# A change to a kernel

A Trainium2 kernel in raw Bass. Each change is traced through the code before it is run; then its result is given, and at the end why.

## The inputs

From the reference program:

~~~python
kernel_name = 'mk_conv_seq_d4_conv_nhwc512_r4_6b8c22'
~~~

The reference program's inputs, by name, type and shape:

~~~text
x: float32 [8, 16, 16, 128]
L0_conv_gn_gamma: float32 [128]
L0_conv_gn_beta: float32 [128]
L0_conv_wq: float32 [128, 128]
L0_conv_bq: float32 [128]
L0_conv_wk: float32 [128, 128]
L0_conv_bk: float32 [128]
L0_conv_wv: float32 [128, 128]
L0_conv_bv: float32 [128]
L1_conv_Wq: float32 [128, 16]
L1_conv_bq: float32 [16]
L1_conv_Wk: float32 [128, 16]
L1_conv_bk: float32 [16]
L1_conv_Wv: float32 [128, 128]
L1_conv_bv: float32 [128]
L1_conv_gamma: float32 [1]
L2_conv_Wb: float32 [128, 16]
L2_conv_Wc: float32 [128, 16]
L2_conv_Wd: float32 [128, 128]
L2_conv_gamma: float32 [1]
L3_conv_w_q: float32 [128, 128]
L3_conv_b_q: float32 [128]
L3_conv_w_k: float32 [128, 128]
L3_conv_b_k: float32 [128]
L3_conv_w_v: float32 [128, 128]
L3_conv_b_v: float32 [128]
L3_conv_w_o: float32 [128, 128]
L3_conv_b_o: float32 [128]
~~~

## The kernel

This version passes the check below. Parts that the changes do not touch are left out, as marked.

~~~python
import numpy as np
import concourse.bass as bass
from concourse import mybir
from contextlib import ExitStack
IMAGES, SIDE, C = 8, 16, 128
TOK = SIDE * SIDE
TILES = TOK // 128
GROUPS = 16
GN_EPS = 1e-3
DQK = C // 8
HEADS, DH = 8, 16
PSIDE = SIDE // 2
PTOK = PSIDE * PSIDE
# ... lines 14 to 22 stand in the diff
BIG = float(2 ** 100)
def constants():
    n = np.full(PSIDE, 3.0)
    n[-1] = 2.0
    f = {"ident": np.eye(128), "group_avg": np.kron(np.eye(GROUPS), np.full((C // GROUPS,) * 2, 0.5 * GROUPS / C)),
         "inv_count": np.broadcast_to((1.0 / np.outer(n, n)).reshape(1, PTOK), (128, PTOK))}
    left, right = np.zeros((128, 128)), np.zeros((128, TILES * STRIP))
    rows = np.kron(np.eye(STRIP // SIDE), np.ones((1, SIDE)))
    left[:MASK_ROWS - 1], left[MASK_ROWS - 1] = np.tile(rows, STRIPS), 1.0
    right[:MASK_ROWS - 1], right[MASK_ROWS - 1] = np.tile(rows, TILES) * BIG, -BIG
    b = {"mask_left": left, "mask_right": right}
    return {k: v.astype(np.float32) for k, v in f.items()}, {k: v.astype(np.float32) for k, v in b.items()}
def arrange(i):
    def column(v):
        out = np.zeros((128, 1), np.float32)
        out[:v.shape[0], 0] = v
# ... lines 39 to 65 stand in the diff
    ALU, ACT, AX = mybir.AluOpType, mybir.ActivationFunctionType, mybir.AxisListType
    x_v = x.rearrange("b (t a) w c -> (a w) b t c", t=TILES)
    out_v = out.rearrange("b (t a) w c -> b (a w) t c", t=TILES)
    ctx = ExitStack()
    with ctx:
        def sb(name, shape, dt=f32):
            return ctx.enter_context(nc.sbuf_tensor(name, shape, dt))
        def sem(name):
            return ctx.enter_context(nc.semaphore(name))
        CONST_F, CONST_B, W0, W12, W3 = range(5)
        packed = [sb(f"packed{n}", [128, ap.shape[1]], bf16 if n == CONST_B else f32) for n, (ap, _) in enumerate(packs)]
        part = {name: packed[n][:, a:b] for n, (_, where) in enumerate(packs) for name, (a, b) in where.items()}
        ident, group_avg, inv_count = part["ident"], part["group_avg"], part["inv_count"]
        mask_l, mask_r = part["mask_left"][0:MASK_ROWS, :], part["mask_right"][0:MASK_ROWS, :]
        x_all = sb("x_all", [128, IMAGES, TILES, C])
        x_in = [x_all[:, g] for g in range(IMAGES)]
        xT = [sb(f"xT{g}", [128, TOK]) for g in range(IMAGES)]
        qT = [sb(f"qT{g}", [128, 2, TOK]) for g in range(IMAGES)]
        v = [sb(f"v{g}", [128, TILES, C]) for g in range(IMAGES)]
        prob = [sb(f"prob{g}", [128, TILES, 512]) for g in range(IMAGES)]
        probT = [sb(f"probT{g}", [128, TILES, 512]) for g in range(IMAGES)]
        negmax = [sb(f"negmax{g}", [128, TILES, HEADS]) for g in range(IMAGES)]
        total = [sb(f"total{g}", [128, TILES]) for g in range(IMAGES)]
        inv = [sb(f"inv{g}", [128, TILES, HEADS]) for g in range(IMAGES)]
        stats = sb("stats", [128, IMAGES, 2, 3])
        means = sb("means", [128, IMAGES])
        spread = sb("spread", [128, IMAGES, 2])
        scale_gn, shift_gn = sb("scale_gn", [128, IMAGES]), sb("shift_gn", [128, IMAGES])
# ... lines 94 to 143 stand in the diff
        s_x = [sem(f"x_loaded{g}") for g in range(IMAGES)]
        s_y = sem("y_stored")
        s_warm, s_half, s_zero = sem("warm_up_set"), sem("half_set"), sem("zeros_set")
        s_gated, s_bias = sem("gates_applied"), sem("biases_scaled")
        s_norm, s_moments, s_rstd, s_factors, s_normed = (sem(n) for n in (
# ... lines 149 to 188 stand in the diff
                nc.gpsimd.tensor_tensor(var_gn[:, at], var_gn[:, at], neg_half[:, :], ALU.pow).then_inc(s_rstd, 1)
            pool.wait_ge(s_packed[W12], 16)
            pool.wait_ge(s_packed[W0], 16)
            for w, gate in (("w1v", "gamma1"), ("w2v", "gamma2")):
# ... lines 193 to 216 stand in the diff
                    nc.gpsimd.tensor_tensor(w[:, :, 0:PSIDE - 1], w[:, :, 0:PSIDE - 1], xi[:, :, 2::2], ALU.add)\
                        .then_inc(s_pool, 1)
                    pool.wait_ge(s_pool, first + 2)
                    nc.gpsimd.tensor_tensor(p, w[:, 0::2, :], w[:, 1::2, :], ALU.add).then_inc(s_pool, 1)
                    pool.wait_ge(s_pool, first + 3)
                    nc.gpsimd.tensor_tensor(p[:, 0:PSIDE - 1, :], p[:, 0:PSIDE - 1, :], w[:, 2::2, :], ALU.add).then_inc(s_pool, 1)
                    pool.wait_ge(s_pool, first + 4)
                    nc.gpsimd.tensor_tensor(p, p, view(inv_count, PSIDE), ALU.mult).then_inc(s_pool, 1)
        @block.scalar
        def _(act):
            act.dma_start(packed[CONST_F][:, :], packs[CONST_F][0]).then_inc(s_packed[CONST_F], 16)
            for g in range(2, IMAGES, 4):
                act.dma_start(x_all[:, g:g + 2], x_v[:, g:g + 2]).then_inc(s_x[g], 16)
            act.dma_start(packed[W12][:, :], packs[W12][0]).then_inc(s_packed[W12], 16)
            act.dma_start(packed[CONST_B][:, :], packs[CONST_B][0]).then_inc(s_packed[CONST_B], 16)
            act.dma_start(packed[W3][:, :], packs[W3][0]).then_inc(s_packed[W3], 16)
            def normalise(g):
                act.wait_ge(s_factors, 2 * (g // HALF + 1))
                raw = view(psum("xT", 0, g - g % 2)[:, :], 2)[:, g % 2, :] if g < HALF else xT[g][:, :]
                nc.scalar.activation(xT[g][:, :], raw, ACT.Identity, bias=shift_gn[:, g:g + 1], scale=scale_gn[:, g:g + 1])\
                    .then_inc(*(drained_by("xT", 0, g - 1) if g < HALF and g % 2 else (s_normed, 1)))
            def values(layer, g):
                wait_filled(act, "v", layer, g)
                nc.scalar.activation(v[g][:, :, :], view(psum("v", layer, g)[:, 0:TOK], TILES), ACT.Copy)\
                    .then_inc(*drained_by("v", layer, g))
            def queries_keys(layer, g):
                wait_filled(act, "qk", layer, g)
                for n in range(2 * 2):
                    to, ps = qT[g + n // 2][0:DQK, n % 2, :], psum("qk", layer, g)[STRIP * n:STRIP * n + DQK, 0:TOK]
                    if layer == 1:
                        last = nc.scalar.activation(to, ps, ACT.Relu, bias=part[("bq1", "bk1")[n % 2]][0:DQK])
                    else:
                        last = nc.scalar.activation(to, ps, ACT.Copy)
                last.then_inc(*drained_by("qk", layer, g))
            def exponentials(layer, g):
                keys = keys_of(layer)
                act.wait_ge(s_max, nth("scores", layer, g))
                for t in range(TILES):
# ... lines 255 to 281 stand in the diff
                wait_filled(act, "xT", 0, g)
                for n in range(2):
                    last = nc.scalar.activation(xT[g + n][:, :], view(psum("xT", 0, g)[:, :], 2)[:, n, :], ACT.Copy)
                last.then_inc(*drained_by("xT", 0, g))
            for step, layer, g in sequence:
                if step == "norm":
                    normalise(g)
                if step == "qk" and layer > 0:
# ... lines 290 to 327 stand in the diff
            def link(ins):
                ins.then_inc(s_norm, 1)
                steps[0] += 1
                dve.wait_ge(s_norm, steps[0])
            def moments(g):
                (wait_filled if g < HALF else wait_drained)(dve, "xT", 0, g - g % 2)
                raw = view(psum("xT", 0, g - g % 2)[:, :], 2)[:, g % 2, :] if g < HALF else xT[g][:, :]
                nc.vector.bn_stats(stats[:, g, :, :], raw).then_inc(s_moments, 1)
            def deviations(g):
                at = slice(g, g + HALF)
# ... lines 338 to 345 left out
                nc.vector.tensor_tensor(spread[:, at, :], spread[:, at, :], stats[:, at, :, 2], ALU.add)\
                    .then_inc(*drained_by("group mean", 0, g))
            def variances(g):
                at = slice(g, g + HALF)
                wait_filled(dve, "group var", 0, g)
                nc.vector.tensor_reduce(out=var_gn[:, at], in_=psum("group var", 0, g)[:, 0:2 * HALF].rearrange("p (g h) -> p g h", h=2),
                                        op=ALU.add, axis=AX.X).then_inc(*drained_by("group var", 0, g))
                dve.wait_ge(s_packed[W0], 16)
                link(nc.vector.tensor_scalar(means[:, at], means[:, at], -1.0, part["gn_gamma"], ALU.mult, ALU.mult))
            def factors(g):
                at = slice(g, g + HALF)
# ... lines 357 to 362 left out
                nc.vector.tensor_scalar(part["bq3"], part["bq3"], float(DH) ** -0.5, None, ALU.mult).then_inc(s_bias, 1)
# ... lines 364 to 369 left out
            def maxima(layer, g):
                wait_filled(dve, "scores", layer, g)
                nc.vector.tensor_reduce(out=negmax[g][:, :, 0], in_=view(psum("scores", layer, g)[:, 0:TILES * keys_of(layer)], TILES),
                                        op=ALU.max, axis=AX.X, negate=True).then_inc(s_max, 1)
            def scale_prob(layer, g):
                wait_drained(dve, "scores", layer, g)
                nc.vector.reciprocal(inv[g][:, :, 0], total[g][:, :]).then_inc(s_inv, 1)
                dve.wait_ge(s_inv, nth("scale", layer, g))
                p = prob[g][:, :, 0:TOK]
                nc.vector.tensor_tensor(p, p, inv[g][:, :, 0:1].broadcast_to([128, TILES, TOK]), ALU.mult).then_inc(s_scaled, 1)
            def turn_windows(g):
                wait_drained(dve, "scores", 1, g)
                nc.vector.reciprocal(inv[g][:, :, 0], total[g][:, :]).then_inc(s_turn, 1)
                dve.wait_ge(s_turn, TURN_STEPS * g + 1)
                p = prob[g][:, :, 0:STRIP]
                nc.vector.tensor_tensor(p, p, inv[g][:, :, 0:1].broadcast_to([128, TILES, STRIP]), ALU.mult).then_inc(s_turn, 1)
                dve.wait_ge(s_turn, TURN_STEPS * g + 2)
                dve.wait_ge(s_windows, g + 1)
                for s in range(STRIPS):
                    at = slice(STRIP * s, STRIP * s + STRIP)
                    last = nc.vector.transpose(windows[g][at, :, at], p[at])
                last.then_inc(s_turn, 1)
            def update(layer, g):
                wait_filled(dve, "o", layer, g)
                ps = psum("o", layer, g)[:, 0:TOK]
                if layer < 2:
                    last = nc.vector.scalar_tensor_tensor(out=xT[g][:, :], in0=ps, scalar=part[("bv0", "bv1")[layer]],
                                                          in1=xT[g][:, :], op0=ALU.add, op1=ALU.add)
# ... lines 398 to 420 stand in the diff
            moments(HALF)
            variances(0)
            moments(HALF + 1)
            moments(HALF + 2)
            factors(0)
            moments(HALF + 3)
            deviations(HALF)
            variances(HALF)
            factors(HALF)
            for step, layer, g in sequence:
                if step == "qk" and layer == 0:
# ... lines 432 to 475 stand in the diff
            def averages(kind, g, of):
                mm(begin(kind, 0, g)[:, 0:2 * HALF], group_avg, of, start=True, stop=True).then_inc(*filled_by(kind, 0, g))
            def image_ready(layer, g):
                if layer == 0 and g < HALF and g % 2:
                    wait_drained(pe, "xT", 0, g - 1)
                elif layer == 0:
                    pe.wait_ge(s_normed, g // 2 + 1 if g < HALF else g - HALF // 2 + 1)
                else:
                    wait_drained(pe, "o", layer - 1, g)
            def project(layer, g):
# ... lines 486 to 495 left out
                last.then_inc(*filled_by("qk", layer, g))
            def values(layer, g):
# ... lines 498 to 502 left out
            def score(layer, g):
# ... lines 504 to 508 left out
                for t in range(TILES):
                    at = slice(128 * t, 128 * t + 128)
                    if layer == 1:
                        for s in range(STRIPS):
                            rows = slice(128 * t + STRIP * s, 128 * t + STRIP * s + STRIP)
# ... lines 514 to 517 left out
                last.then_inc(*filled_by("scores", layer, g))
            def turn_prob(layer, g):
                ps = begin("probT", layer, g)
                pe.wait_ge(s_scaled, nth("scale", layer, g))
# ... lines 522 to 524 left out
                last.then_inc(*filled_by("probT", layer, g))
            def apply(layer, g):
# ... lines 527 to 529 left out
                else:
                    wait_drained(pe, "probT", layer, g)
                vals = v[g]
                ps = begin("o", layer, g)
                for k in range(TILES):
                    if layer == 1:
                        last = mm(ps[:, 128 * k:128 * k + 128], vals[:, k, :], windows[g][:, k, :],
                                  start=True, stop=True)
                    else:
# ... lines 539 to 606 stand in the diff
                ps = begin("xT", 0, g)
                for n in range(2 * TILES):
                    last = transpose(ps[:, 128 * n:128 * n + 128], x_in[g + n // TILES][:, n % TILES, :], ident)
                last.then_inc(*filled_by("xT", 0, g))
            def group_means(g):
                pe.wait_ge(s_moments, g + HALF)
# ... lines 613 to 623 left out
            pe.wait_ge(s_packed[CONST_F], 16)
# ... lines 625 to 636 left out
            pe.wait_ge(s_packed[W0], 16)
            for step, layer, g in sequence:
                if step == "qk":
                    project(layer, g)
                if step == "group var":
                    group_variances(g)
                if step == "v":
                    if layer == 1 and g == 0:
# ... lines 645 to 657 stand in the diff
                if step == "kv":
# ... lines 659 to 676 stand in the diff
    import numpy as _np
    import ml_dtypes as _mld
    import concourse.bacc as _bacc
    from concourse import mybir as _mybir
    from concourse.bass_utils import run_bass_kernel_spmd as _run
    nc = _bacc.Bacc("TRN2", target_bir_lowering=False, num_devices=1)
# ... lines 683 to 686 left out
    for n, group in enumerate(groups):
        where, at = {}, 0
# ... lines 689 to 695 left out
        packs.append((nc.dram_tensor(f"in_pack{n}_dram", a.shape, _mybir.dt.from_np(a.dtype), kind="ExternalInput").ap(), where))
# ... lines 697 to 701 left out
~~~

## The check

Each version is built for the chip and then run in the instruction-level simulator with its race detector on. The run must end, and the outputs must be finite and agree with the reference within bounds. A version can fail by a data race, a semaphore race, a deadlock, NaN or inf, wrong values, a read of memory that it has not written, or a refusal by the build. The simulator fills memory that was never written with NaN and refuses most reads of bytes that still belong to an earlier tile.

## Change 1, to the kernel above

~~~diff
--- before.py
+++ after.py
@@ -14,9 +14,11 @@
 HKEY = PTOK // HEADS
 KEYS = HKEY * HEADS
 STRIPS, STRIP = 4, 32
-HALVES = HEADS // STRIPS
-HTOK = TOK // HEADS
-PAIRS = HEADS // 2
+TWO = HEADS // STRIPS
+PAIR = 2
+HEADS2 = PAIR * HEADS
+PAIRS = IMAGES // 2
+FIRST_SCORES = 5
 BANKS = 8
 MASK_ROWS = STRIP // SIDE + 1
 HALF = IMAGES // 2
@@ -39,27 +41,19 @@
         return out
     def everywhere(v):
         return np.broadcast_to(v.reshape(1, -1), (128, v.size))
-    def strips(w):
-        out = np.zeros((w.shape[0], HEADS, STRIP), np.float32)
-        out[:, :, 0:DH] = w.reshape(-1, HEADS, DH)
-        return out.reshape(w.shape[0], HALVES * 128)
-    def pair(k, v):
-        both = np.stack([k.reshape(-1, HEADS, DH), v.reshape(-1, HEADS, DH)], axis=2)
-        return np.repeat(both[:, :, None], STRIPS, axis=2)
     def strip(w):
         return np.concatenate([w, np.zeros((w.shape[0], STRIP - w.shape[1]), np.float32)], axis=1)
-    bq3 = strips(i["L3_conv_b_q"].reshape(1, C)).reshape(HALVES, 128)
-    bkv3 = pair(i["L3_conv_b_k"], i["L3_conv_b_v"]).reshape(HEADS, 128).T
     return [
         {"w0q": i["L0_conv_wq"], "w0k": i["L0_conv_wk"], "w0v": i["L0_conv_wv"],
          "gn_gamma": column(i["L0_conv_gn_gamma"]), "gn_beta": column(i["L0_conv_gn_beta"]),
          "bq0": column(i["L0_conv_bq"]), "bk0": column(i["L0_conv_bk"]), "bv0": column(i["L0_conv_bv"]),
          "bq1": column(i["L1_conv_bq"]), "bk1": column(i["L1_conv_bk"]), "bv1": column(i["L1_conv_bv"]),
-         "gamma1": everywhere(i["L1_conv_gamma"]), "gamma2": everywhere(i["L2_conv_gamma"]), "bq3": bq3.T},
+         "gamma1": everywhere(i["L1_conv_gamma"]), "gamma2": everywhere(i["L2_conv_gamma"]),
+         "bq3": column(i["L3_conv_b_q"])},
         {"w1q": strip(i["L1_conv_Wq"]), "w1k": strip(i["L1_conv_Wk"]), "w1v": i["L1_conv_Wv"],
          "w2q": strip(i["L2_conv_Wb"]), "w2k": strip(i["L2_conv_Wc"]), "w2v": i["L2_conv_Wd"]},
-        {"w3q": strips(i["L3_conv_w_q"]), "w3o": i["L3_conv_w_o"], "bo3": column(i["L3_conv_b_o"]), "bkv3": bkv3,
-         "w3kv": pair(i["L3_conv_w_k"], i["L3_conv_w_v"]).reshape(128, HEADS * 128)},
+        {"w3q": i["L3_conv_w_q"], "w3k": i["L3_conv_w_k"], "w3v": i["L3_conv_w_v"], "w3o": i["L3_conv_w_o"],
+         "bk3": column(i["L3_conv_b_k"]), "bo3": column(i["L3_conv_b_o"]), "bv3": everywhere(i["L3_conv_b_v"])},
     ]
 def build(nc, x, packs, out):
     f32, bf16 = mybir.dt.float32, mybir.dt.bfloat16
@@ -94,50 +88,74 @@
         var_gn, neg_half = sb("var_gn", [128, IMAGES]), sb("neg_half", [128, HALF])
         warm, warm_up = sb("warm", [128, 1]), sb("warm_up", [128, TOK], bf16)
         poolT = [sb(f"poolT{i}", [128, 2, PSIDE, PSIDE]) for i in range(IMAGES // 2)]
-        kdiag = [sb(f"kdiag{i}", [128, STRIPS, 2 * HEADS * KEYS]) for i in range(IMAGES // 2)]
-        vdiag = [sb(f"vdiag{i}", [128, 2 * HEADS, 2, DH]) for i in range(IMAGES // 2)]
+        q3 = [sb(f"q3_{i}", [128, PAIR, TOK]) for i in range(PAIRS)]
+        kT = [sb(f"kT{i}", [128, PAIR * PTOK]) for i in range(PAIRS)]
+        vt = [sb(f"vt{i}", [128, C]) for i in range(PAIRS)]
+        kdiag = [sb(f"kdiag{i}", [128, TWO, HEADS, PAIR * PTOK]) for i in range(PAIRS)]
+        vdiag = sb("vdiag", [128, PAIRS, HEADS2, TWO, DH + 1])
+        inv3 = sb("inv_pv", [128, PAIRS, STRIPS, HEADS])
+        on = [sb(f"on{i}", [128, PAIR * TILES, C]) for i in range(PAIRS)]
+        oT = [sb(f"oT{i}", [128, PAIR * TILES, 128]) for i in range(PAIRS)]
+        k_dram = [nc.dram_tensor(f"k_rows{i}", (128, PAIR * PTOK), f32, kind="Internal").ap() for i in range(PAIRS)]
+        v_dram = [nc.dram_tensor(f"v_rows{i}", (PAIR * PTOK, C), f32, kind="Internal").ap() for i in range(PAIRS)]
         windows = [probT[g][:, 1, 0:TOK].rearrange("p (t q) -> p t q", t=TILES) for g in range(IMAGES)]
         poolW = [prob[g][:, 0, 0:SIDE * PSIDE].rearrange("p (h w) -> p h w", w=PSIDE) for g in range(IMAGES)]
-        oT, y, xb = [qT[g][:, 0, :] for g in range(IMAGES)], x_in, [qT[g][:, 1, :] for g in range(IMAGES)]
+        y, xb = x_in, [qT[g][:, 1, :] for g in range(IMAGES)]
         bank = [ctx.enter_context(nc.psum_tensor(f"bank{b}", [128, 512], f32)) for b in range(BANKS)]
         steps = [("norm", 0, 0), ("qk", 0, 4), ("v", 0, 3), ("scores", 0, 3), ("scale", 0, 2), ("probT", 0, 3), ("o", 0, 6)]
         steps += [("qk", 1, 1), ("v", 1, 1), ("scores", 1, 2), ("turn", 1, 2), ("o", 1, 2)]
         steps += [("qk", 2, 1), ("v", 2, 1), ("scores", 2, 3), ("scale", 2, 2), ("probT", 2, 2), ("o", 2, 2)]
-        steps += [("pool", 3, 1), ("kv", 3, 3), ("q", 3, 3), ("vd", 3, 1), ("scores3", 3, 1), ("share3", 3, 2), ("probT3", 3, 2),
-                  ("xb", 3, 1), ("pv", 3, 1), ("x", 3, 2), ("y", 3, 6)]
+        steps += [("pool", 3, 1)]
         due, start = [], 0
         for n, (kind, layer, distance) in enumerate(steps):
             start += distance
             for g in range(IMAGES):
-                if kind not in ("kv", "vd") and (kind, layer) not in (("qk", 1), ("qk", 2)):
+                if (kind, layer) not in (("qk", 1), ("qk", 2)):
                     due.append((start + g, -n, kind, layer, g))
                 elif g % 2:
                     due.append((start + g, -n, kind, layer, g - 1))
+        period = [("scores", 0), ("turn3", 1), ("copy3", 1), ("soft0", 0), ("pv2", 1), ("exp0", 0), ("share2", 1), ("q", -1), ("soft1", 0),
+                  ("pv3", 1), ("share3", 1), ("turn0", 0), ("copy0", 0), ("exp1", 0), ("kv", -2), ("values", -2), ("soft2", 0), ("o", 1), ("turn1", 0),
+                  ("exp2", 0), ("copy1", 0), ("y", 1), ("soft3", 0), ("out", 1), ("turn2", 0), ("exp3", 0),
+                  ("copy2", 0), ("xb", 0), ("pv0", 0), ("share0", 0), ("pv1", 0), ("share1", 0)]
+        for n, (kind, behind) in enumerate(period):
+            for p in range(PAIRS):
+                due.append((start + FIRST_SCORES + PAIR * (p + behind + n / len(period)), -n - len(steps), kind, 3, PAIR * p))
         sequence = [task[2:] for task in sorted(due)]
         sequence.insert(sequence.index(("qk", 1, 0)), ("setup", 1, 0))
         sequence.insert(sequence.index(("qk", 0, 1)), ("group var", 0, HALF))
         order = [("xT", 0, 0), ("xT", 0, 2)]
         order += [("xT", 0, 4), ("group mean", 0, 0), ("xT", 0, 6), ("group var", 0, 0)]
         order += [("group mean", 0, HALF)]
-        parts_of = {"kv": ("kv0", "kv1"), "scores3": ("scores0", "scores1"), "probT3": ("probT0", "probT1"),
-                    "norm": (), "scale": (), "turn": (), "pool": (), "setup": (), "xb": (), "share3": ()}
+        no_bank = {(kind, layer) for kind, layer, _ in steps if kind in ("norm", "scale", "turn", "pool")} | {("setup", 1)}
+        home = {**{f"scores{r}": r for r in range(STRIPS)}, "y": 0, "turn0": 4, "turn1": 5, "turn2": 4, "turn3": 5,
+                "pv0": 6, "pv1": 7, "pv2": 6, "pv3": 5, "q": 7, "kv": 7, "o": 6}
         for step, layer, g in sequence:
-            order += [(kind, layer, g) for kind in parts_of.get(step, (step,))]
-        place = {tile: n for n, tile in enumerate(order)}
+            if layer == 3:
+                parts = [f"scores{r}" for r in range(STRIPS)] if step == "scores" else [step] if step in home else []
+                order += [(kind, layer, g) for kind in parts]
+            elif (step, layer) not in no_bank:
+                order += [(step, layer, g)]
+        place, uses, ring = {}, [0] * BANKS, 0
+        for tile in order:
+            b = home[tile[0]] if tile[1] == 3 else ring % BANKS
+            ring += tile[1] < 3
+            uses[b] += 1
+            place[tile] = b, uses[b]
         filled = [sem(f"filled{b}") for b in range(BANKS)]
         drained = [sem(f"drained{b}") for b in range(BANKS)]
         def psum(kind, layer, g=0):
-            return bank[place[kind, layer, g] % BANKS]
+            return bank[place[kind, layer, g][0]]
         def filled_by(kind, layer, g=0):
-            return filled[place[kind, layer, g] % BANKS], 1
+            return filled[place[kind, layer, g][0]], 1
         def drained_by(kind, layer, g=0):
-            return drained[place[kind, layer, g] % BANKS], 1
-        def count(kind, layer, g=0):
-            return place[kind, layer, g] // BANKS + 1
+            return drained[place[kind, layer, g][0]], 1
         def wait_filled(eng, kind, layer, g=0):
-            eng.wait_ge(filled[place[kind, layer, g] % BANKS], count(kind, layer, g))
+            b, n = place[kind, layer, g]
+            eng.wait_ge(filled[b], n)
         def wait_drained(eng, kind, layer, g=0):
-            eng.wait_ge(drained[place[kind, layer, g] % BANKS], count(kind, layer, g))
+            b, n = place[kind, layer, g]
+            eng.wait_ge(drained[b], n)
         def view(ap, n):
             return ap.rearrange("p (n f) -> p n f", n=n)
         s_packed = [sem(f"packed_loaded{n}") for n in range(len(packs))]
@@ -149,40 +167,63 @@
             "norm_step", "channel_moments", "inverse_deviations", "norm_factors", "x_normed"))
         s_windows, s_turn = sem("windows_cleared"), sem("window_step")
         s_max, s_inv, s_scaled = (sem(n) for n in ("max_ready", "inv_ready", "prob_scaled"))
-        s_strips_act = sem("kdiag_strips_by_scalar")
         s_pool, s_xb = sem("pool_step"), sem("output_bias_added")
-        s_strips, s_max3, s_exp3, s_inv3, s_share3 = (sem(n) for n in (
-            "kdiag_strips_by_vector", "max3_ready", "exp3_ready", "inv3_step", "prob3_scaled"))
+        s_key_rows = sem("key_channels_ready")
+        s_rows_out = [sem(f"rows_in_dram{i}") for i in range(PAIRS)]
+        s_keys, s_vals = [sem(f"keys_placed{i}") for i in range(PAIRS)], [sem(f"values_placed{i}") for i in range(PAIRS)]
+        s_max3, s_exp3, s_inv3 = (sem(n) for n in ("max3_ready", "exp3_ready", "inv3_ready"))
         def nth(step, layer, g):
-            return [(s, l, n) for s, l, n in sequence if s == step].index((step, layer, g)) + 1
+            return [(s, l, n) for s, l, n in sequence if s == step and l < 3].index((step, layer, g)) + 1
         def keys_of(layer):
             return STRIP if layer == 1 else TOK
-        def kv_strip(g, k, b):
-            at, half = slice(STRIP * b, STRIP * b + STRIP), HEADS // 2
-            to = kdiag[g // 2][at, b, :].rearrange("p (j c m) -> p c j m", c=HEADS, m=HKEY)[:, half * k:half * k + half, :, :]
-            return to, prob[g + k][at, 1, :].rearrange("p (c j m) -> p c j m", c=half, m=HKEY)
+        units = [(step, g) for step, layer, g in sequence if layer == 3]
+        def unit(kind, g, r):
+            return [(s[:-1], n, int(s[-1])) for s, n in units if s[:-1] == kind and s[-1].isdigit()].index((kind, g, r)) + 1
+        def prob3(g, r):
+            return prob[g + r // 2][:, r % 2, :]
+        def probT3(g, r):
+            return probT[g + r // 2][:, r % 2, :]
         POOL_STEPS, TURN_STEPS = 5, 3
-        DVE_STRIPS = 1
-        EARLY, LATE = 2, 2
         block = ctx.enter_context(nc.Block())
-        def clear_kdiag(eng, g):
-            at = slice(g % 2 * HEADS * KEYS, (g % 2 + 1) * HEADS * KEYS)
-            eng.memset(kdiag[g // 2][:, :, at], 0.0).then_inc(s_zero, 1)
         @block.sync
         def _(sp):
             for g in range(0, IMAGES, 4):
                 sp.dma_start(x_all[:, g:g + 2], x_v[:, g:g + 2]).then_inc(s_x[g], 16)
             sp.dma_start(packed[W0][:, :], packs[W0][0]).then_inc(s_packed[W0], 16)
-            for g in range(IMAGES):
-                wait_drained(sp, "y", 3, g)
-                sp.dma_start(out_v[g], y[g][:, :, :]).then_inc(s_y, 16)
+            for step, layer, g in sequence:
+                if step == "kv":
+                    i = g // PAIR
+                    sp.wait_ge(s_key_rows, i + 1)
+                    sp.dma_start(k_dram[i], kT[i][:, :]).then_inc(s_rows_out[i], 16)
+                if step == "values":
+                    i = g // PAIR
+                    wait_drained(sp, "kv", 3, g)
+                    sp.dma_start(v_dram[i], vt[i][:, :]).then_inc(s_rows_out[i], 16)
+                    if i == 0:
+                        sp.wait_ge(s_zero, PAIRS + 1 + TWO)
+                    sp.wait_ge(s_rows_out[i], 32)
+                    rows = k_dram[i].rearrange("(c e) n -> e c n", e=DH)
+                    for c in range(HEADS):
+                        sp.dma_start(kdiag[i][DH * c:DH * c + DH, c % TWO, :, :], rows).then_inc(s_keys[i], 16)
+                    rows = v_dram[i].rearrange("(j m) (c e) -> (m c) j e", m=HEADS, e=DH)
+                    for x in range(TWO):
+                        sp.dma_start(vdiag[KEYS * x:KEYS * x + KEYS, i, :, x, 0:DH], rows).then_inc(s_vals[i], 16)
+                if step == "out":
+                    wait_drained(sp, "y", 3, g)
+                    for k in range(PAIR):
+                        sp.dma_start(out_v[g + k], y[g + k][:, :, :]).then_inc(s_y, 16)
             sp.wait_ge(s_y, 16 * IMAGES)
         @block.gpsimd
         def _(pool):
             nc.gpsimd.memset(neg_half[:, :], -0.5).then_inc(s_half, 1)
             pool.wait_ge(s_half, 1)
-            for g in range(EARLY, IMAGES - LATE):
-                clear_kdiag(nc.gpsimd, g)
+            for i in range(PAIRS):
+                nc.gpsimd.memset(kdiag[i][:, :, :, :], 0.0).then_inc(s_zero, 1)
+            nc.gpsimd.memset(vdiag[:, :, :, :, :], 0.0).then_inc(s_zero, 1)
+            pool.wait_ge(s_zero, PAIRS + 1)
+            for x in range(TWO):
+                nc.gpsimd.memset(vdiag[KEYS * x:KEYS * x + KEYS, :, :, x, DH:], 1.0).then_inc(s_zero, 1)
+                pool.wait_ge(s_zero, PAIRS + 2 + x)
             for n in range(2):
                 wait_drained(pool, "group var", 0, n * HALF)
                 at = slice(n * HALF, (n + 1) * HALF)
@@ -193,24 +234,14 @@
                 nc.gpsimd.tensor_scalar(part[w], part[w], part[gate], None, ALU.mult).then_inc(s_gated, 1)
             for g in range(IMAGES):
                 nc.gpsimd.memset(windows[g], 0.0).then_inc(s_windows, 1)
-            for late in range(IMAGES - LATE, IMAGES):
-                clear_kdiag(nc.gpsimd, late)
-            for i in range(IMAGES // 2):
-                nc.gpsimd.memset(vdiag[i][:, :, :, :], 0.0).then_inc(s_zero, 1)
             for step, layer, g in sequence:
-                if step == "share3":
-                    pool.wait_ge(s_inv3, 2 * (g + 1))
-                    for t in range(TILES):
-                        p = view(prob[g][:, t, :], HEADS)
-                        nc.gpsimd.tensor_tensor(p, p, inv[g][:, t, :].unsqueeze(2).broadcast_to([128, HEADS, KEYS]), ALU.mult)\
-                            .then_inc(s_share3, 1)
                 if step == "xb":
-                    wait_filled(pool, "scores1", 3, g)
-                    nc.gpsimd.tensor_scalar(xb[g], xT[g][:, :], part["bo3"], None, ALU.add).then_inc(s_xb, 1)
+                    for k in range(PAIR):
+                        nc.gpsimd.tensor_scalar(xb[g + k], xT[g + k][:, :], part["bo3"], None, ALU.add).then_inc(s_xb, 1)
                 if step == "pool":
                     wait_drained(pool, "o", 2, g)
                     xi = xT[g][:, :].rearrange("p (h w) -> p h w", w=SIDE)
-                    w, p = poolW[g], poolT[g // 2][:, g % 2, :, :]
+                    w, p = poolW[g], poolT[g // PAIR][:, g % PAIR, :, :]
                     first = g * POOL_STEPS
                     nc.gpsimd.tensor_tensor(w[:, :, :], xi[:, :, 0::2], xi[:, :, 1::2], ALU.add).then_inc(s_pool, 1)
                     pool.wait_ge(s_pool, first + 1)
@@ -255,27 +286,24 @@
                     last = nc.scalar.activation(prob[g][:, t, 0:keys], psum("scores", layer, g)[:, keys * t:keys * t + keys],
                                                 ACT.Exp, bias=negmax[g][:, t, 0:1], accum_out=total[g][:, t:t + 1])
                 last.then_inc(*drained_by("scores", layer, g))
-            def kv_strips(g):
-                for k in range(2):
-                    wait_drained(act, f"kv{k}", 3, g)
-                    for b in range(DVE_STRIPS, STRIPS):
-                        last = nc.scalar.activation(*kv_strip(g, k, b), ACT.Copy)
-                last.then_inc(s_strips_act, 1)
             def queries3(g):
                 wait_filled(act, "q", 3, g)
-                for a in range(HALVES):
-                    last = nc.scalar.activation(qT[g][:, a, :], psum("q", 3, g)[:, TOK * a:TOK * a + TOK], ACT.Identity,
-                                                bias=part["bq3"][:, a:a + 1], scale=float(DH) ** -0.5)
-                last.then_inc(*drained_by("q", 3, g))
-            def values3(g):
-                wait_filled(act, "vd", 3, g)
-                ps = psum("vd", 3, g)[:, 0:2 * PAIRS * STRIP].rearrange("p (i e) -> p i e", e=STRIP)
-                vd = vdiag[g // 2][:, :, :, :].rearrange("p (i two) c e -> p i two c e", two=2)
-                for c2 in range(2):
-                    for odd in range(2):
-                        last = nc.scalar.activation(vd[KEYS * c2:KEYS * c2 + KEYS, :, odd, c2, :],
-                                                    ps[KEYS * odd:KEYS * odd + KEYS, :, DH:], ACT.Copy)
-                last.then_inc(*drained_by("vd", 3, g))
+                nc.scalar.activation(q3[g // PAIR][:, :, :], view(psum("q", 3, g)[:, :], PAIR), ACT.Identity, bias=part["bq3"],
+                                     scale=float(DH) ** -0.5).then_inc(*drained_by("q", 3, g))
+            def keys3(g):
+                wait_filled(act, "kv", 3, g)
+                nc.scalar.activation(kT[g // PAIR][:, :], psum("kv", 3, g)[:, 0:PAIR * PTOK], ACT.Identity, bias=part["bk3"])\
+                    .then_inc(s_key_rows, 1)
+            def exponential3(g, r):
+                wait_drained(act, f"scores{r}", 3, g)
+                nc.scalar.activation(prob3(g, r), prob3(g, r), ACT.Exp).then_inc(s_exp3, 1)
+            def copy3(g, r):
+                wait_filled(act, f"turn{r}", 3, g)
+                nc.scalar.activation(probT3(g, r), psum(f"turn{r}", 3, g)[:, :], ACT.Copy).then_inc(*drained_by(f"turn{r}", 3, g))
+            def outputs3(g):
+                wait_filled(act, "o", 3, g)
+                nc.scalar.activation(oT[g // PAIR][:, :, :], view(psum("o", 3, g)[:, :], PAIR * TILES), ACT.Copy)\
+                    .then_inc(*drained_by("o", 3, g))
             act.wait_ge(s_packed[CONST_F], 16)
             nc.scalar.activation(warm[:, :], ident[:, 0:1], ACT.Exp)
             for g in range(HALF, IMAGES, 2):
@@ -290,38 +318,30 @@
                     queries_keys(layer, g)
                 if step == "v":
                     values(layer, g)
-                if step == "scores":
+                if step == "scores" and layer < 3:
                     exponentials(layer, g)
                 if step == "probT":
                     wait_filled(act, "probT", layer, g)
                     keys = TILES * keys_of(layer)
                     nc.scalar.activation(probT[g][:, 0, 0:keys], psum("probT", layer, g)[:, 0:keys], ACT.Copy)\
                         .then_inc(*drained_by("probT", layer, g))
-                if step == "kv":
-                    if g == 0:
-                        act.wait_ge(s_zero, IMAGES + IMAGES // 2)
-                    kv_strips(g)
                 if step == "q":
                     if g == 0:
                         act.wait_ge(s_bias, 2)
                     queries3(g)
-                if step == "vd":
-                    values3(g)
-                if step == "scores3":
-                    for t in range(TILES):
-                        wait_drained(act, f"scores{t}", 3, g)
-                        nc.scalar.activation(prob[g][:, t, :], prob[g][:, t, :], ACT.Exp).then_inc(s_exp3, 1)
-                if step == "probT3":
-                    for t in range(TILES):
-                        wait_filled(act, f"probT{t}", 3, g)
-                        nc.scalar.activation(probT[g][:, t, :], psum(f"probT{t}", 3, g)[:, :], ACT.Copy)\
-                            .then_inc(*drained_by(f"probT{t}", 3, g))
-                if step == "x":
-                    wait_filled(act, "x", 3, g)
-                    nc.scalar.activation(y[g], view(psum("x", 3, g)[:, 0:TOK], TILES), ACT.Copy).then_inc(*drained_by("x", 3, g))
-                if step == "pv":
-                    wait_filled(act, "pv", 3, g)
-                    nc.scalar.activation(oT[g], psum("pv", 3, g)[:, 0:TOK], ACT.Copy).then_inc(*drained_by("pv", 3, g))
+                if step == "kv":
+                    keys3(g)
+                for r in range(STRIPS):
+                    if step == f"exp{r}":
+                        exponential3(g, r)
+                    if step == f"copy{r}":
+                        copy3(g, r)
+                if step == "o" and layer == 3:
+                    outputs3(g)
+                if step == "out":
+                    wait_filled(act, "y", 3, g)
+                    nc.scalar.activation(x_all[:, g:g + PAIR].rearrange("p i t c -> p (i t c)"), psum("y", 3, g)[:, :], ACT.Copy)\
+                        .then_inc(*drained_by("y", 3, g))
         @block.vector
         def _(dve):
             steps = [0]
@@ -398,23 +418,30 @@
                 else:
                     last = nc.vector.tensor_tensor(xT[g][:, :], ps, xT[g][:, :], ALU.add)
                 last.then_inc(*drained_by("o", layer, g))
-            def scores3(g, t):
-                wait_filled(dve, f"scores{t}", 3, g)
-                s3 = view(psum(f"scores{t}", 3, g)[:, :], HEADS)
-                nc.vector.tensor_reduce(out=negmax[g][:, t, :], in_=s3, op=ALU.max, axis=AX.X, negate=True).then_inc(s_max3, 1)
-                dve.wait_ge(s_max3, TILES * g + t + 1)
-                nc.vector.tensor_tensor(view(prob[g][:, t, :], HEADS), s3,
-                                        negmax[g][:, t, :].unsqueeze(2).broadcast_to([128, HEADS, KEYS]), ALU.add)\
-                    .then_inc(*drained_by(f"scores{t}", 3, g))
-            def sums3(g):
-                dve.wait_ge(s_exp3, TILES * (g + 1))
-                nc.vector.tensor_reduce(out=inv[g][:, :, :], in_=prob[g][:, :, :].rearrange("p t (c m) -> p t c m", c=HEADS),
-                                        op=ALU.add, axis=AX.X).then_inc(s_inv3, 1)
-                dve.wait_ge(s_inv3, 2 * g + 1)
-                nc.vector.reciprocal(inv[g][:, :, :], inv[g][:, :, :]).then_inc(s_inv3, 1)
+            def soft3(g, r):
+                wait_filled(dve, f"scores{r}", 3, g)
+                s3, i = view(psum(f"scores{r}", 3, g)[:, :], HEADS), g // PAIR
+                nc.vector.tensor_reduce(out=negmax[g + r // 2][:, r % 2, :], in_=s3, op=ALU.max, axis=AX.X, negate=True).then_inc(s_max3, 1)
+                dve.wait_ge(s_max3, unit("soft", g, r))
+                nc.vector.tensor_tensor(view(prob3(g, r), HEADS), s3,
+                                        negmax[g + r // 2][:, r % 2, :].unsqueeze(2).broadcast_to([128, HEADS, KEYS]), ALU.add)\
+                    .then_inc(*drained_by(f"scores{r}", 3, g))
+            def share3(g, r):
+                i = g // PAIR
+                wait_filled(dve, f"pv{r}", 3, g)
+                ps = view(psum(f"pv{r}", 3, g)[:, 0:HEADS * (DH + 1)], HEADS)
+                nc.vector.reciprocal(inv3[:, i, r, :], ps[:, :, DH]).then_inc(s_inv3, 1)
+                dve.wait_ge(s_inv3, unit("share", g, r))
+                to = on[i][:, :, TWO * DH * r:TWO * DH * r + TWO * DH].rearrange("p n (x e) -> p n x e", x=TWO)
+                nc.vector.tensor_tensor(to, ps[:, :, 0:DH].rearrange("p (n x) e -> p n x e", x=TWO),
+                                        inv3[:, i, r, :].rearrange("p (n x) -> p n x", x=TWO).unsqueeze(3)
+                                        .broadcast_to([128, PAIR * TILES, TWO, DH]), ALU.mult).then_inc(*drained_by(f"pv{r}", 3, g))
+            def values3(g):
+                wait_filled(dve, "kv", 3, g)
+                dve.wait_ge(s_key_rows, g // PAIR + 1)
+                nc.vector.tensor_tensor(vt[g // PAIR][:, :], psum("kv", 3, g)[:, PAIR * PTOK:PAIR * PTOK + C], part["bv3"], ALU.add)\
+                    .then_inc(*drained_by("kv", 3, g))
             nc.vector.memset(warm_up[:, :], 0.0).then_inc(s_warm, 1)
-            for g in range(EARLY):
-                clear_kdiag(nc.vector, g)
             for g in range(HALF):
                 moments(g)
             deviations(0)
@@ -432,44 +459,26 @@
                     queries_keys0(g)
                 if step == "setup":
                     prepare()
-                if step == "scores":
+                if step == "scores" and layer < 3:
                     maxima(layer, g)
                 if step == "scale":
                     scale_prob(layer, g)
                 if step == "turn":
                     turn_windows(g)
-                if step == "o":
+                if step == "o" and layer < 3:
                     update(layer, g)
-                if step == "kv":
-                    if g == 0:
-                        dve.wait_ge(s_packed[W3], 16)
-                        dve.wait_ge(s_zero, IMAGES + IMAGES // 2)
-                    half = HEADS // 2
-                    for k in range(2):
-                        wait_filled(dve, f"kv{k}", 3, g)
-                        bias = part["bkv3"][:, half * k:half * k + half].unsqueeze(2).broadcast_to([128, half, 2 * PTOK])
-                        nc.vector.tensor_tensor(view(prob[g + k][:, 1, :], half), view(psum(f"kv{k}", 3, g)[:, :], half), bias,
-                                                ALU.add).then_inc(*drained_by(f"kv{k}", 3, g))
-                    for k in range(2):
-                        wait_drained(dve, f"kv{k}", 3, g)
-                        for b in range(DVE_STRIPS):
-                            last = nc.vector.tensor_copy(*kv_strip(g, k, b))
-                    last.then_inc(s_strips, 1)
-                if step == "scores3":
-                    for t in range(TILES):
-                        scores3(g, t)
-                if step == "share3":
-                    sums3(g)
-                if step == "y":
-                    wait_filled(dve, "y", 3, g)
-                    wait_drained(dve, "x", 3, g)
-                    nc.vector.tensor_tensor(y[g], view(psum("y", 3, g)[:, 0:TOK], TILES), y[g], ALU.add)\
-                        .then_inc(*drained_by("y", 3, g))
+                for r in range(STRIPS):
+                    if step == f"soft{r}":
+                        soft3(g, r)
+                    if step == f"share{r}":
+                        share3(g, r)
+                if step == "values":
+                    values3(g)
         @block.tensor
         def _(pe):
             mm, transpose = nc.tensor.matmul, nc.tensor.transpose
             def begin(kind, layer, g=0):
-                b, n = place[kind, layer, g] % BANKS, count(kind, layer, g)
+                b, n = place[kind, layer, g]
                 if n > 1:
                     pe.wait_ge(drained[b], n - 1)
                 return bank[b]
@@ -539,68 +548,63 @@
                         last = mm(ps[:, 0:TOK], vals[:, k, :], probT[g][:, 0, TOK * k:TOK * k + TOK], start=k == 0, stop=k == TILES - 1)
                 last.then_inc(*filled_by("o", layer, g))
             def keys_values3(g):
-                pe.wait_ge(s_pool, (g + 2) * POOL_STEPS)
-                half = HEADS // 2
-                for k in range(2):
-                    ps = begin(f"kv{k}", 3, g)
-                    for c in range(half * k, half * k + half):
-                        at = 128 * (c % half)
-                        last = mm(ps[:, at:at + 2 * PTOK], part["w3kv"][:, 128 * c:128 * c + 128],
-                                  poolT[g // 2][:, :, :, :].rearrange("p i h w -> p (i h w)"), start=True, stop=True)
-                    last.then_inc(*filled_by(f"kv{k}", 3, g))
+                pe.wait_ge(s_pool, (g + PAIR) * POOL_STEPS)
+                ps, pooled = begin("kv", 3, g), poolT[g // PAIR][:, :, :, :].rearrange("p i h w -> p (i h w)")
+                mm(ps[:, 0:PAIR * PTOK], part["w3k"], pooled, start=True, stop=True)
+                mm(ps[:, PAIR * PTOK:PAIR * PTOK + C], pooled, part["w3v"], start=True, stop=True).then_inc(*filled_by("kv", 3, g))
             def queries3(g):
                 ps = begin("q", 3, g)
-                for a in range(HALVES):
-                    last = mm(ps[:, TOK * a:TOK * a + TOK], part["w3q"][:, 128 * a:128 * a + 128], xT[g][:, :], start=True, stop=True)
+                for k in range(PAIR):
+                    wait_drained(pe, "o", 2, g + k)
+                    last = mm(ps[:, TOK * k:TOK * k + TOK], part["w3q"], xT[g + k][:, :], start=True, stop=True)
                 last.then_inc(*filled_by("q", 3, g))
-            def turn_values3(g):
-                pe.wait_ge(s_strips, g // 2 + 1)
-                ps = begin("vd", 3, g)
-                for i in range(2 * PAIRS):
-                    last = transpose(ps[:, STRIP * i:STRIP * i + STRIP], kdiag[g // 2][0:STRIP, 0, 128 * i:128 * i + 128],
-                                     ident[0:STRIP, 0:STRIP])
-                last.then_inc(*filled_by("vd", 3, g))
-            def score3(g, t):
+            def scores3(g):
                 wait_drained(pe, "q", 3, g)
-                pe.wait_ge(s_strips, g // 2 + 1)
-                pe.wait_ge(s_strips_act, g // 2 + 1)
-                ps = begin(f"scores{t}", 3, g)
-                for a in range(HALVES):
-                    for s in range(STRIPS):
-                        j = STRIPS * t + s
-                        key = KEYS * (HEADS * (g % 2) + j)
-                        last = mm(view(ps[STRIP * s:STRIP * s + STRIP, TOK * a:TOK * a + TOK], STRIPS),
-                                  qT[g][:, a, HTOK * j:HTOK * j + HTOK], kdiag[g // 2][:, :, key:key + KEYS], start=True, stop=True)
-                last.then_inc(*filled_by(f"scores{t}", 3, g))
-            def turn_prob3(g, t):
-                pe.wait_ge(s_share3, TILES * g + t + 1)
-                ps = begin(f"probT{t}", 3, g)
-                for p in range(PAIRS):
-                    last = transpose(ps[:, 128 * p:128 * p + 128], prob[g][:, t, 128 * p:128 * p + 128], ident)
-                last.then_inc(*filled_by(f"probT{t}", 3, g))
-            def apply3(g):
-                wait_drained(pe, "vd", 3, g - g % 2)
-                ps = begin("pv", 3, g)
-                for t in range(TILES):
-                    wait_drained(pe, f"probT{t}", 3, g)
-                    for p in range(PAIRS):
-                        for s in range(STRIPS):
-                            at, j = HTOK * (STRIPS * t + s), STRIPS * t + s
-                            last = mm(ps[STRIP * p:STRIP * p + STRIP, at:at + HTOK],
-                                      vdiag[g // 2][:, HEADS * (g % 2) + j, :, :].rearrange("p c e -> p (c e)"),
-                                      probT[g][:, t, 128 * p + STRIP * s:128 * p + STRIP * s + STRIP], start=True, stop=True)
-                last.then_inc(*filled_by("pv", 3, g))
-            def turn_back(g):
-                pe.wait_ge(s_xb, g + 1)
-                ps = begin("x", 3, g)
-                for t in range(TILES):
-                    last = transpose(ps[:, C * t:C * t + C], xb[g][:, 128 * t:128 * t + 128], ident)
-                last.then_inc(*filled_by("x", 3, g))
+                pe.wait_ge(s_keys[g // PAIR], 16 * HEADS)
+                banks = [begin(f"scores{r}", 3, g) for r in range(STRIPS)]
+                for n in range(PAIR * TILES):
+                    for u in range(STRIPS):
+                        for r in range(STRIPS):
+                            at, tok = slice(STRIP * r, STRIP * r + STRIP), HKEY * (STRIPS * n + u)
+                            to = banks[r][STRIP * u:STRIP * u + STRIP, TWO * KEYS * n:TWO * KEYS * n + TWO * KEYS]
+                            last = mm(to.rearrange("p (x m c) -> p x m c", x=TWO, m=HKEY),
+                                      q3[g // PAIR][at, n // TILES, 128 * (n % TILES) + STRIP * u:128 * (n % TILES) + STRIP * u + STRIP],
+                                      kdiag[g // PAIR][at, :, :, tok:tok + HKEY].rearrange("p x c m -> p x m c"), start=True, stop=True)
+                            if n == PAIR * TILES - 1 and u == STRIPS - 1:
+                                last.then_inc(*filled_by(f"scores{r}", 3, g))
+            def turn_prob3(g, r):
+                pe.wait_ge(s_exp3, unit("exp", g, r))
+                ps = begin(f"turn{r}", 3, g)
+                for n in range(PAIR * TILES):
+                    last = transpose(ps[:, 128 * n:128 * n + 128], prob3(g, r)[:, 128 * n:128 * n + 128], ident)
+                last.then_inc(*filled_by(f"turn{r}", 3, g))
+            def apply3(g, r):
+                wait_drained(pe, f"turn{r}", 3, g)
+                if r == 0:
+                    pe.wait_ge(s_vals[g // PAIR], 16 * TWO)
+                ps = begin(f"pv{r}", 3, g)
+                wide = TWO * (DH + 1)
+                for n in range(PAIR * TILES):
+                    for u in range(STRIPS):
+                        last = mm(ps[STRIP * u:STRIP * u + STRIP, wide * n:wide * n + wide],
+                                  probT3(g, r)[:, 128 * n + STRIP * u:128 * n + STRIP * u + STRIP],
+                                  vdiag[:, g // PAIR, STRIPS * n + u, :, :].rearrange("p x e -> p (x e)"), start=True, stop=True)
+                last.then_inc(*filled_by(f"pv{r}", 3, g))
+            def turn_outputs3(g):
+                for r in range(STRIPS):
+                    wait_drained(pe, f"pv{r}", 3, g)
+                ps = begin("o", 3, g)
+                for n in range(PAIR * TILES):
+                    last = transpose(ps[:, 128 * n:128 * n + 128], on[g // PAIR][:, n, :], ident)
+                last.then_inc(*filled_by("o", 3, g))
             def out3(g):
-                wait_drained(pe, "pv", 3, g)
+                pe.wait_ge(s_xb, g + PAIR)
+                wait_drained(pe, "o", 3, g)
                 ps = begin("y", 3, g)
-                for t in range(TILES):
-                    last = mm(ps[:, C * t:C * t + C], oT[g][:, 128 * t:128 * t + 128], part["w3o"], start=True, stop=True)
+                for n in range(PAIR * TILES):
+                    to, at = ps[:, C * n:C * n + C], 128 * (n % TILES)
+                    mm(to, xb[g + n // TILES][:, at:at + 128], ident, start=True, stop=False)
+                    last = mm(to, oT[g // PAIR][:, n, :], part["w3o"], start=False, stop=True)
                 last.then_inc(*filled_by("y", 3, g))
             def turn_images(g):
                 pe.wait_ge(s_x[g], 16)
@@ -645,13 +649,13 @@
                         pe.wait_ge(s_packed[W12], 16)
                         pe.wait_ge(s_gated, 2)
                     values(layer, g)
-                if step == "scores":
+                if step == "scores" and layer < 3:
                     if layer == 1 and g == 0:
                         pe.wait_ge(s_packed[CONST_B], 16)
                     score(layer, g)
                 if step == "probT":
                     turn_prob(layer, g)
-                if step == "o":
+                if step == "o" and layer < 3:
                     apply(layer, g)
                 if step in ("q", "kv") and g == 0:
                     pe.wait_ge(s_packed[W3], 16)
@@ -659,18 +663,15 @@
                     keys_values3(g)
                 if step == "q":
                     queries3(g)
-                if step == "vd":
-                    turn_values3(g)
-                if step == "scores3":
-                    for t in range(TILES):
-                        score3(g, t)
-                if step == "probT3":
-                    for t in range(TILES):
-                        turn_prob3(g, t)
-                if step == "pv":
-                    apply3(g)
-                if step == "x":
-                    turn_back(g)
+                if step == "scores" and layer == 3:
+                    scores3(g)
+                for r in range(STRIPS):
+                    if step == f"turn{r}":
+                        turn_prob3(g, r)
+                    if step == f"pv{r}":
+                        apply3(g, r)
+                if step == "o" and layer == 3:
+                    turn_outputs3(g)
                 if step == "y":
                     out3(g)
 def kernel(**inputs):
~~~

### Trace

1. Hunks in order.
- Constants: `TWO`=2, `PAIR`=2, `HEADS2`=16, `PAIRS`=4; `HKEY`=8, `KEYS`=64.
- `arrange`: plain w3q/w3k/w3v, columns bq3/bk3, broadcast bv3.
- Buffers: q3, kT, vt, kdiag, vdiag, inv3, on, oT, DRAM `k_rows`/`v_rows`.
- Schedule: `period` of 32 layer-3 steps, `home` banks, ring for layers below 3, `place` as (bank, use).
- Semaphores: s_key_rows, s_rows_out, s_keys, s_vals, s_exp3, s_inv3; the strip and share semaphores go.
- SP: row stores, scattering loads, outputs. Pool: memsets, xb. ACT, DVE, PE: new layer-3 bodies.

2. Space. Old kdiag+vdiag per partition: 65536+8192=73728. New: q3 8192, kT 2048, vt 2048, kdiag 32768, vdiag 8704, inv3 512, on 8192, oT 8192 = 70656. W3 also shrinks. No pressure.

3. Keys. `mm(ps[:, 0:PAIR * PTOK], part["w3k"], pooled` gives [channel, 128 tokens]; ACT adds bk3 into kT. SP stores kT, then `"(c e) n -> e c n"` makes 16 x 8 x 128, written to `kdiag[i][DH * c:DH * c + DH, c % TWO, :, :]`. For c=0: partitions 0-15, x=0; c=3: 48-63, x=1; c=7: 112-127, x=1. The regions are disjoint and the other x stays zero. These plain DMA copies have no 32-partition start demand.

4. Scores. Strip r holds query chunks 2r and 2r+1. The moving operand is [32, x 2, m 8, c 8], 128 columns. `tok = HKEY * (STRIPS * n + u)`: n=0,u=0 gives 0; n=2,u=0 gives 64, where image 1 starts; n=3,u=3 gives 120, ending at 128. Output is partitions 32u, columns 128n, at most 512. The zero half keeps the two chunks separate. Could different row tiles collide in one bank? The Trainium skill's PSUM page warns of that, but row tile r always writes `banks[r]`. Tile starts of 0/32/64/96 are legal by the TensorE page. Every matmul has start=True and nothing accumulates here.

5. Softmax. `view(psum(...), HEADS)` is 8 groups (n,x) of 64 keys, so maxima are per token and chunk. The tensor_tensor has one PSUM input and one SBUF input. Exp runs in place after `wait_drained(act, f"scores{r}"...)`. Transposes give rows (x,m,c), matching step 6.

6. Values. vt is [token, channel]. `"(j m) (c e) -> (m c) j e"`: m steps 128, c steps 16, and 8*16=128, so the merge is uniform. It lands in `vdiag[KEYS * x:..., i, :, x, 0:DH]`; column DH holds 1.0 in the same x block only. The product is 2*17=34 columns per n, 136 in all; column 16 is the denominator. share3 writes `on` at 32r+16x+e, the right channel. Its operands have three free dimensions, within the 3-D tensor_tensor form. The denominator is at least 1, since the largest exponential is exp(0).

7. Output. The o bank is [channel, token]. out3 accumulates xb.T through ident, then oT with w3o, back to back; the next n's start=True clears bits of a finished group only. ACT writes `p (i t c)` in the order of n = 2*image+t. Residual and bo3 are both in xb.

8. Zero clears. s_zero gets 4+1+2=7; SP waits `PAIRS + 1 + TWO`=7 before the first scatter. The ones memset follows `wait_ge(s_zero, PAIRS + 1)`. Later pairs follow on SP. PE meets the clears through s_keys and s_vals.

9. DMA semaphores. s_rows_out[i]: two stores, one wait at 32. s_keys[i]: eight loads, wait 128. s_vals[i]: two, wait 32. s_y: 8*16=128. Each wait demands the whole total, so the DMA page's partial-count hazard does not arise. The DRAM readback is behind the 32.

10. Does xb read bo3 before it is loaded? The old `wait_filled(pool, "scores1", 3, g)` is gone, and Pool's printed waits name W12 and W0, not W3. PE waits `s_packed[W3]` at kv(0), due start+5+2*(-2+14/32)=start+1.875. Layer-2 o(g) is due start-1+g, so o(3) follows that wait on PE. xb(0) is due start+6.69, after pool(6), whose `wait_drained(pool, "o", 2, g)` comes from DVE after PE filled o(6). W3 is therefore ordered ahead through PE and DVE. xT[g], xT[g+1] and the old qT reads are covered by the same Pool waits.

11. bv3 and bk3 are read after `wait_filled(..., "kv", 3, g)`, hence after W3; bq3 after s_bias 2. ACT and DVE both read bank 7 for kv: DVE waits s_key_rows, so the reads do not overlap, and only DVE's later read drains.

12. Could bank order deadlock? Every engine walks one `sequence`, so it is enough that each wait refers to an earlier step. Bank 7: q(7), kv(14) drained at values(15), pv1(30) at share1(31). Bank 6: pv2(4)/share2(6), o(17), pv0(28)/share0(29). Bank 5: turn3(1)/copy3(2), pv3(9)/share3(10), turn1(18)/copy1(20). Bank 4: turn0(11)/copy0(12), turn2(24)/copy2(26). Bank 0: scores(0)/soft0(3), y(21)/out(23). Layer-below-3 tiles are drained inside their own step. Each use n waits drained n-1, so increments are serial per bank.

13. Cross-step order. q(p) is due start+3.44+2p, after o(2,2p+1) at start+2p. kv(p) is due start+1.875+2p, after pool(2p+1). turn3 of p falls after exp3(25), pv2 after copy2(26), o after share3(10), y after o(17). SP's first out is at start+8.44; the last kv is at start+7.875 and the last values at start+7.94. No cycle.

14. Counts. unit("soft") for the first is 1; for the last pair's soft3, 16; s_max3 rises once per soft. The exp and share counts work alike. s_xb needs g+2, and xb adds one per image. nth filters `l < 3`, so layer-3 "scores" do not shift s_max.

15. Reused memory. prob serves poolW until pooling ends; soft3 waits scores, which waits s_keys, kT, kv and `s_pool` at (g+2)*5. probT is last read by PE's layer-2 apply, before turn on PE. x_all is rewritten only after y is filled, long after the image transposes.

16. Legality. Pool touches SBUF only. The vdiag memset has four free dimensions and is contiguous. The three-dimensional moving pattern fits an element-step layout; the Trainium skill states no lower matmul limit. Left-out lines with removed names cannot be checked.

17. No fault found. The riskiest new access is the Pool read of bo3 without its own wait; PE's W3 wait at kv(0), followed by `wait_drained(pool, "o", 2, g)`, closes it. Residual risk lies in operand-form refusals. The forecast is a pass.

Verdict before the run: it passes the check (chance of passing: 86 in 100).

### Result

The version passed the check. It also gave the right result on a Trainium2 chip.

## Why change 1 passed

A near version deadlocked:

~~~text
DeadlockException: Deadlock detected!
simulate(): machine quiescent with 21 timeline(s) still parked — deadlock:
  core 0 I-1674: parked on SemWait { wait: SyncWait { sync_type: semaphore, id: 153, ant_name: Some("keys_placed0"), wait_mode: sem_ge_imm, wait_value: Some(128), wait_reg: None }, receive_overhead_ns: 12 }
  core 0 I-2455: parked on SemWait { wait: SyncWait { sync_type: semaphore, id: 96, ant_name: Some("barrier_Pool_Activation_PE_DVE_SP_gather"), wait_mode: sem_ge_imm, wait_value: Some(4), wait_reg: None }, receive_overhead_ns: 8 }
[cut]
~~~

From that version to this one:

~~~diff
--- before.py
+++ after.py
@@ -19,5 +19,5 @@
 HEADS2 = PAIR * HEADS
 PAIRS = IMAGES // 2
-FIRST_SCORES = 7
+FIRST_SCORES = 5
 BANKS = 8
 MASK_ROWS = STRIP // SIDE + 1
@@ -169,5 +169,5 @@
         s_max, s_inv, s_scaled = (sem(n) for n in ("max_ready", "inv_ready", "prob_scaled"))
         s_pool, s_xb = sem("pool_step"), sem("output_bias_added")
-        s_key_rows, s_val_rows = sem("key_channels_ready"), sem("value_tokens_ready")
+        s_key_rows = sem("key_channels_ready")
         s_rows_out = [sem(f"rows_in_dram{i}") for i in range(PAIRS)]
         s_keys, s_vals = [sem(f"keys_placed{i}") for i in range(PAIRS)], [sem(f"values_placed{i}") for i in range(PAIRS)]
@@ -198,5 +198,5 @@
                 if step == "values":
                     i = g // PAIR
-                    sp.wait_ge(s_val_rows, i + 1)
+                    wait_drained(sp, "kv", 3, g)
                     sp.dma_start(v_dram[i], vt[i][:, :]).then_inc(s_rows_out[i], 16)
                     if i == 0:
@@ -600,12 +600,10 @@
             def out3(g):
                 pe.wait_ge(s_xb, g + PAIR)
+                wait_drained(pe, "o", 3, g)
                 ps = begin("y", 3, g)
-                for k in range(PAIR):
-                    for t in range(TILES):
-                        at = TOK * k + C * t
-                        mm(ps[:, at:at + C], xb[g + k][:, 128 * t:128 * t + 128], ident, start=True, stop=False, skip_group_check=True)
-                wait_drained(pe, "o", 3, g)
                 for n in range(PAIR * TILES):
-                    last = mm(ps[:, C * n:C * n + C], oT[g // PAIR][:, n, :], part["w3o"], start=False, stop=True, skip_group_check=True)
+                    to, at = ps[:, C * n:C * n + C], 128 * (n % TILES)
+                    mm(to, xb[g + n // TILES][:, at:at + 128], ident, start=True, stop=False)
+                    last = mm(to, oT[g // PAIR][:, n, :], part["w3o"], start=False, stop=True)
                 last.then_inc(*filled_by("y", 3, g))
             def turn_images(g):
~~~

SP issues its transfers in one instruction stream. In step "values" it must learn that DVE has written `vt[i]` before the store to `v_dram[i]`; the 8 key scatters and 2 value scatters of that pair come after that wait. The passing version has `wait_drained(sp, "kv", 3, g)`. Its increment is printed: `values3` ends in `.then_inc(*drained_by("kv", 3, g))`, on the instruction that writes `vt`, so completion of that write is what SP sees.

The near version had `sp.wait_ge(s_val_rows, i + 1)`. The listed differences remove that semaphore's creation and this wait, but no increment of it, and `values3` is not among them. So nothing ever raised it. SP stopped at `i` = 0, no key scatter was issued, and `pe.wait_ge(s_keys[g // PAIR], 16 * HEADS)` stayed below 128: the message's I-1674 on `keys_placed0`. I-2455 at the closing barrier is a follower. SP's own parked wait is likely in the cut part.

The rule comes from the code: a wait needs increments that reach its value. The chip run of the passing version gave the right result; the near version on a chip is not run.

The trace in hindsight. The forecast was right. Steps 12 and 13 carried the no-deadlock finding, and step 11's "only DVE's later read drains" supplies the increment that SP needs. But no step quoted SP's `wait_drained(sp, "kv", 3, g)` or matched it to that increment, and step 17 named `bo3` as the riskiest read instead.

Step 12 is false in "Layer-below-3 tiles are drained inside their own step": PE fills `("group var", 0, HALF)` at the inserted sequence step, while DVE drains it in `variances(HALF)`, before its loop over `sequence`.

The recounted sums, 70656 bytes, 7 clears, 128 and 32 DMA counts and the due times, hold. The result settles step 16's doubt about operand forms and left-out names for this build.

To carry over. When a change gives a queue's wait a new or different semaphore, find the printed increment that raises that same semaphore to the awaited value, and check that the incrementing instruction is the one that writes the data, a later compute instruction of the same engine, or an instruction (a DMA too) whose engine has by then waited for that write or drained it, before tracing schedule order.
